# One more field looked up by one-hot matmul, the last one-hot chunk moved to the scalar engine, and the transposes of later tiles rescheduled

A Trainium2 kernel in raw Bass, reviewed for correctness before it was run.

## The reference

~~~python
import numpy as np
import jax
import jax.numpy as jnp
def _softmax(x, axis=-1):
    return jax.nn.softmax(x, axis=axis)
def _gelu(x):
    return jax.nn.gelu(x, approximate=True)
def _silu(x):
    return jax.nn.silu(x)
def _sigmoid(x):
    return jax.nn.sigmoid(x)
def _layernorm(x, axis=-1, eps=1e-05):
    m = jnp.mean(x, axis=axis, keepdims=True)
    v = jnp.var(x, axis=axis, keepdims=True)
    return (x - m) / jnp.sqrt(v + eps)
def _scatter_add(tgt, idx, src, axis=0):
    return tgt.at[idx].add(src)
def _segment_sum(src, seg, n):
    return jax.ops.segment_sum(src, seg, n)
kernel_name = 'mk_dlrm_tower_d1_rec_r8_a22263'
def setup_inputs(seed: int=0):
    np.random.seed(seed)
    _w = jnp.asarray
    def _rec_inputs():
        import jax
        import jax.numpy as jnp
        _tk = jax.random.key(seed)
        ids = jnp.stack([jax.random.randint(jax.random.fold_in(_tk, 200 + f), (512,), 0, v, jnp.int32) for f, v in enumerate([1250, 1000, 1250, 125000, 12500, 1000, 12500, 12500, 1250, 1250, 1250, 1000, 12500, 1250, 12500, 1250, 1000, 1000, 1250, 12500, 12500, 12500, 1000, 1250, 1000, 1000])], axis=1)
        tbl_0 = 0.05 * jax.random.normal(jax.random.fold_in(_tk, 500 + 0), (1250, 128), jnp.float32)
        tbl_1 = 0.05 * jax.random.normal(jax.random.fold_in(_tk, 500 + 1), (1000, 128), jnp.float32)
        tbl_2 = 0.05 * jax.random.normal(jax.random.fold_in(_tk, 500 + 2), (1250, 128), jnp.float32)
        tbl_3 = 0.05 * jax.random.normal(jax.random.fold_in(_tk, 500 + 3), (125000, 128), jnp.float32)
        tbl_4 = 0.05 * jax.random.normal(jax.random.fold_in(_tk, 500 + 4), (12500, 128), jnp.float32)
        tbl_5 = 0.05 * jax.random.normal(jax.random.fold_in(_tk, 500 + 5), (1000, 128), jnp.float32)
        tbl_6 = 0.05 * jax.random.normal(jax.random.fold_in(_tk, 500 + 6), (12500, 128), jnp.float32)
        tbl_7 = 0.05 * jax.random.normal(jax.random.fold_in(_tk, 500 + 7), (12500, 128), jnp.float32)
        tbl_8 = 0.05 * jax.random.normal(jax.random.fold_in(_tk, 500 + 8), (1250, 128), jnp.float32)
        tbl_9 = 0.05 * jax.random.normal(jax.random.fold_in(_tk, 500 + 9), (1250, 128), jnp.float32)
        tbl_10 = 0.05 * jax.random.normal(jax.random.fold_in(_tk, 500 + 10), (1250, 128), jnp.float32)
        tbl_11 = 0.05 * jax.random.normal(jax.random.fold_in(_tk, 500 + 11), (1000, 128), jnp.float32)
        tbl_12 = 0.05 * jax.random.normal(jax.random.fold_in(_tk, 500 + 12), (12500, 128), jnp.float32)
        tbl_13 = 0.05 * jax.random.normal(jax.random.fold_in(_tk, 500 + 13), (1250, 128), jnp.float32)
        tbl_14 = 0.05 * jax.random.normal(jax.random.fold_in(_tk, 500 + 14), (12500, 128), jnp.float32)
        tbl_15 = 0.05 * jax.random.normal(jax.random.fold_in(_tk, 500 + 15), (1250, 128), jnp.float32)
        tbl_16 = 0.05 * jax.random.normal(jax.random.fold_in(_tk, 500 + 16), (1000, 128), jnp.float32)
        tbl_17 = 0.05 * jax.random.normal(jax.random.fold_in(_tk, 500 + 17), (1000, 128), jnp.float32)
        tbl_18 = 0.05 * jax.random.normal(jax.random.fold_in(_tk, 500 + 18), (1250, 128), jnp.float32)
        tbl_19 = 0.05 * jax.random.normal(jax.random.fold_in(_tk, 500 + 19), (12500, 128), jnp.float32)
        tbl_20 = 0.05 * jax.random.normal(jax.random.fold_in(_tk, 500 + 20), (12500, 128), jnp.float32)
        tbl_21 = 0.05 * jax.random.normal(jax.random.fold_in(_tk, 500 + 21), (12500, 128), jnp.float32)
        tbl_22 = 0.05 * jax.random.normal(jax.random.fold_in(_tk, 500 + 22), (1000, 128), jnp.float32)
        tbl_23 = 0.05 * jax.random.normal(jax.random.fold_in(_tk, 500 + 23), (1250, 128), jnp.float32)
        tbl_24 = 0.05 * jax.random.normal(jax.random.fold_in(_tk, 500 + 24), (1000, 128), jnp.float32)
        tbl_25 = 0.05 * jax.random.normal(jax.random.fold_in(_tk, 500 + 25), (1000, 128), jnp.float32)
        _rk = jax.random.fold_in(_tk, 7)
        r_dense_features = -0.000520686 + 1.00062 * jax.random.normal(jax.random.fold_in(_rk, 101), (512, 128), jnp.float32)
        W_top1 = 0.0405887 * jax.random.normal(jax.random.fold_in(_tk, 801), (607, 512), jnp.float32)
        W_top2 = 0.0441942 * jax.random.normal(jax.random.fold_in(_tk, 802), (512, 256), jnp.float32)
        W_top3 = 0.0625 * jax.random.normal(jax.random.fold_in(_tk, 803), (256, 1), jnp.float32)
        b_top1 = jnp.zeros((512,), jnp.float32)
        b_top2 = jnp.zeros((256,), jnp.float32)
        return (r_dense_features, ids, tbl_0, tbl_1, tbl_2, tbl_3, tbl_4, tbl_5, tbl_6, tbl_7, tbl_8, tbl_9, tbl_10, tbl_11, tbl_12, tbl_13, tbl_14, tbl_15, tbl_16, tbl_17, tbl_18, tbl_19, tbl_20, tbl_21, tbl_22, tbl_23, tbl_24, tbl_25, W_top1, b_top1, W_top2, b_top2, W_top3)
    r_dense_features, ids, tbl_0, tbl_1, tbl_2, tbl_3, tbl_4, tbl_5, tbl_6, tbl_7, tbl_8, tbl_9, tbl_10, tbl_11, tbl_12, tbl_13, tbl_14, tbl_15, tbl_16, tbl_17, tbl_18, tbl_19, tbl_20, tbl_21, tbl_22, tbl_23, tbl_24, tbl_25, W_top1, b_top1, W_top2, b_top2, W_top3 = _rec_inputs()
    def _L0_rec_setup():
        import jax, jax.numpy as jnp
        import numpy as np
        F = 26
        N = F + 1
        _TRIU_I, _TRIU_J = np.triu_indices(N, k=1)
        key = jax.random.key(seed)
        k1, k2 = jax.random.split(key)
        B, D = (2048, 128)
        dense_features = jax.random.normal(k1, (B, D), dtype=jnp.float32)
        sparse_features = jax.random.normal(k2, (B, F, D), dtype=jnp.float32)
        return {'dense_features': dense_features, 'sparse_features': sparse_features}
    _L0_rec_all = _L0_rec_setup()
    _L0_rec_in = {k: v for k, v in _L0_rec_all.items() if k in ()}
    del _L0_rec_all
    return {'r_dense_features': r_dense_features, 'ids': ids, 'tbl_0': tbl_0, 'tbl_1': tbl_1, 'tbl_2': tbl_2, 'tbl_3': tbl_3, 'tbl_4': tbl_4, 'tbl_5': tbl_5, 'tbl_6': tbl_6, 'tbl_7': tbl_7, 'tbl_8': tbl_8, 'tbl_9': tbl_9, 'tbl_10': tbl_10, 'tbl_11': tbl_11, 'tbl_12': tbl_12, 'tbl_13': tbl_13, 'tbl_14': tbl_14, 'tbl_15': tbl_15, 'tbl_16': tbl_16, 'tbl_17': tbl_17, 'tbl_18': tbl_18, 'tbl_19': tbl_19, 'tbl_20': tbl_20, 'tbl_21': tbl_21, 'tbl_22': tbl_22, 'tbl_23': tbl_23, 'tbl_24': tbl_24, 'tbl_25': tbl_25, 'W_top1': W_top1, 'b_top1': b_top1, 'W_top2': W_top2, 'b_top2': b_top2, 'W_top3': W_top3}
def reference(r_dense_features, ids, tbl_0, tbl_1, tbl_2, tbl_3, tbl_4, tbl_5, tbl_6, tbl_7, tbl_8, tbl_9, tbl_10, tbl_11, tbl_12, tbl_13, tbl_14, tbl_15, tbl_16, tbl_17, tbl_18, tbl_19, tbl_20, tbl_21, tbl_22, tbl_23, tbl_24, tbl_25, W_top1, b_top1, W_top2, b_top2, W_top3):
    import jax
    import jax.numpy as jnp
    def _L0_rec_ref(dense_features, sparse_features):
        import jax, jax.numpy as jnp
        import numpy as np
        F = 26
        N = F + 1
        _TRIU_I, _TRIU_J = np.triu_indices(N, k=1)
        combined = jnp.concatenate([dense_features[:, None, :], sparse_features], axis=1)
        interactions = jnp.einsum('bnd,bmd->bnm', combined, combined)
        interactions_flat = interactions[:, _TRIU_I, _TRIU_J]
        return jnp.concatenate([dense_features, interactions_flat], axis=1)
    e = jnp.stack([tbl_0[ids[:, 0]], tbl_1[ids[:, 1]], tbl_2[ids[:, 2]], tbl_3[ids[:, 3]], tbl_4[ids[:, 4]], tbl_5[ids[:, 5]], tbl_6[ids[:, 6]], tbl_7[ids[:, 7]], tbl_8[ids[:, 8]], tbl_9[ids[:, 9]], tbl_10[ids[:, 10]], tbl_11[ids[:, 11]], tbl_12[ids[:, 12]], tbl_13[ids[:, 13]], tbl_14[ids[:, 14]], tbl_15[ids[:, 15]], tbl_16[ids[:, 16]], tbl_17[ids[:, 17]], tbl_18[ids[:, 18]], tbl_19[ids[:, 19]], tbl_20[ids[:, 20]], tbl_21[ids[:, 21]], tbl_22[ids[:, 22]], tbl_23[ids[:, 23]], tbl_24[ids[:, 24]], tbl_25[ids[:, 25]]], axis=1)
    z = _L0_rec_ref(r_dense_features, e)
    z = z.reshape(z.shape[0], -1)
    h = jnp.concatenate([z, r_dense_features], axis=1)
    h = jnp.maximum(h @ W_top1 + b_top1, 0.0)
    h = jnp.maximum(h @ W_top2 + b_top2, 0.0)
    y = h @ W_top3
    return y
_drawn_inputs = setup_inputs
def setup_inputs(seed=0):
    import zlib
    import numpy as np
    out = dict(_drawn_inputs(seed))
    spreads = {'b_top1': (0.0, 0.1), 'b_top2': (0.0, 0.1)}
    factors = {}
    for name, (base, spread) in spreads.items():
        noise = np.random.default_rng([zlib.crc32(name.encode()), seed]).standard_normal(out[name].shape)
        drawn = base * np.exp(spread * noise) if base else spread * noise
        out[name] = jnp.asarray(drawn.astype(out[name].dtype))
    for name, factor in factors.items():
        out[name] = (out[name] * factor).astype(out[name].dtype)
    return out
~~~

## The kernel before

This version passed the check below.

~~~python
from contextlib import ExitStack
import concourse.bass as bass
from concourse import mybir
F32 = mybir.dt.float32
F32R = mybir.dt.float32r
F16 = mybir.dt.float16
I32 = mybir.dt.int32
ALU = mybir.AluOpType
ACT = mybir.ActivationFunctionType
P = 128
Q = 32
NQ = P // Q
HALF = Q // 2
FIELDS = 26
N = FIELDS + 1
COLS = N - 1
RUN = -(-COLS // NQ)
FOUND = [1, 5, 11, 16, 17, 22, 25]
CHUNKS = 8
GROUPS = [(0, 2), (3, 3), (7, 4), (11, 1), (13, 4), (19, 4), (24, 1), (25, 1)]
NG = len(GROUPS)
GATHERED = [v - 1 for first, many in GROUPS for v in range(first, first + many) if v]
assert sorted(FOUND + GATHERED) == list(range(FIELDS))
AFTER_PICK = {3: [0, 1, 2], 4: [3, 4], 5: [5, 6, 7], 6: []}
AFTER_GRAMS = {0: [0, 1], 1: [0, 1], 2: [0, 1]}
AFTER_BLOCK = {0: [[2, 3], [4, 5], [6, 7], []], 1: [[2, 3], [4, 5], [6], [7]], 2: [[2], [3], [], []]}
AFTER_LAYERS = {0: [], 1: [], 2: [4, 5, 6, 7]}
def quadrant_columns(g):
    return min(RUN, COLS - RUN * g)
def pair_row(c, k):
    return c * N - c * (c + 1) // 2 + k - c - 1
def dlrm(nc, dense, ids, tables, w1, b1, w2, b2, w3, out):
    batch = dense.shape[0]
    tiles = batch // P
    n1, n2 = w1.shape[1], w2.shape[1]
    u1, u2 = n1 // P, n2 // P
    half = u1 // 2
    npair = N * (N - 1) // 2
    height = tables[FOUND[0]].shape[0] // CHUNKS
    ctx = ExitStack()
    with ctx:
        def sb(name, shape, dt=F32):
            return ctx.enter_context(nc.sbuf_tensor(name, shape, dt))
        def bank(name):
            return ctx.enter_context(nc.psum_tensor(name, [P, 512], F32))
        def sem(name):
            return ctx.enter_context(nc.semaphore(name))
        ids_sb = sb("ids_sb", [P, tiles, FIELDS], I32)
        ids16 = sb("ids16", [P, tiles, len(FOUND)], F16)
        dense_sb = sb("dense_sb", [P, tiles, P])
        rows = sb("rows", [P, tiles, len(GATHERED), P])
        vecs = sb("vecs", [P, tiles, P, N])
        dense_t = sb("dense_t", [P, tiles, P])
        pair_dots = sb("pair_dots", [P, RUN, P])
        h1 = sb("h1", [P, u1, P])
        h2 = sb("h2", [P, u2, P])
        y_sb = sb("y_sb", [P, tiles])
        row_int = sb("row_int", [P, CHUNKS], I32)
        row = sb("row", [P, CHUNKS])
        table = sb("table", [height, 2, CHUNKS * P])
        high = sb("high", [height, 2, CHUNKS * P], F32R)
        low = sb("low", [height, 2, CHUNKS * P], F32R)
        wanted = sb("wanted", [P, 2, batch], F16)
        onehot = sb("onehot", [height, 2, CHUNKS, batch], F32R)
        w_pair = sb("w_pair", [P, RUN, n1])
        w_dense = sb("w_dense", [P, n1])
        w_again = sb("w_again", [P, n1])
        w2_sb = sb("w2_sb", [P, u1, n2])
        w3_sb = sb("w3_sb", [P, u2])
        b1_sb = sb("b1_sb", [P, u1])
        b2_sb = sb("b2_sb", [P, u2])
        zero = sb("zero", [P, 1])
        ident = sb("ident", [P, P])
        ident16 = sb("ident16", [P, P], F16)
        turned = [bank(f"turned{i}") for i in range(2)]
        gram = [bank(f"gram{i}") for i in range(2)]
        acc = [bank(f"acc{i}") for i in range(2)]
        top = [bank(f"top{i}") for i in range(2)]
        sent_ids, picked = acc, top
        ids_loaded = sem("ids_loaded")
        dense_loaded = sem("dense_loaded")
        table_loaded = [sem(f"table_loaded{s}") for s in range(2)]
        w1_dense_loaded = sem("w1_dense_loaded")
        weights_loaded = sem("weights_loaded")
        gathered = {f: sem(f"gathered{f}") for f in GATHERED}
        zero_made = sem("zero_made")
        weights_cleared = sem("weights_cleared")
        weights_summed = sem("weights_summed")
        ident_cleared = sem("ident_cleared")
        ident_made = sem("ident_made")
        ident16_made = sem("ident16_made")
        row_int_made = sem("row_int_made")
        row_made = sem("row_made")
        ids16_made = sem("ids16_made")
        grams_cleared = sem("grams_cleared")
        ids_sent = sem("ids_sent")
        wanted_made = sem("wanted_made")
        high_made = sem("high_made")
        low_made = sem("low_made")
        onehot_made = sem("onehot_made")
        rows_picked = sem("rows_picked")
        picked_placed = sem("picked_placed")
        transposed = sem("transposed")
        placed = [sem(f"placed_from_bank{b}") for b in range(2)]
        gram_done = sem("gram_done")
        spread = [sem("spread_by_vector"), sem("spread_by_scalar")]
        layer1_done = sem("layer1_done")
        relu1 = [sem("relu1_by_scalar"), sem("relu1_by_vector")]
        layer2_done = sem("layer2_done")
        relu2 = [sem("relu2_by_scalar"), sem("relu2_by_vector")]
        layer3_done = sem("layer3_done")
        y_kept = sem("y_kept")
        stored = sem("stored")
        MISC = 4
        block = ctx.enter_context(nc.Block())
        @block.sync
        def _(sp):
            def load_table(m):
                if m >= 2:
                    sp.wait_ge(low_made, m - 1)
                sp.dma_start(table[:, m % 2, :], tables[FOUND[m]].rearrange("(p c) d -> p (c d)", c=CHUNKS)
                             ).then_inc(table_loaded[m % 2], 16)
            def load_pairs(columns):
                for c in columns:
                    g, j = c // RUN, c % RUN
                    r = P + pair_row(c, c + 1)
                    sp.dma_start(w_pair[Q * g + c + 1:Q * g + N, j, :],
                                 w1[r:r + N - 1 - c, :]).then_inc(weights_loaded, 16)
            sp.dma_start(ids_sb[:, :, :], ids.rearrange("(p t) f -> p t f", t=tiles)).then_inc(ids_loaded, 16)
            load_table(0)
            load_table(1)
            sp.dma_start(dense_sb[:, :, :], dense.rearrange("(p t) d -> p t d", t=tiles)).then_inc(dense_loaded, 16)
            sp.wait_ge(weights_cleared, 1)
            share = -(-COLS // (len(FOUND) - 2))
            for m in range(2, len(FOUND)):
                load_table(m)
                load_pairs(range(share * (m - 2), min(share * (m - 1), COLS)))
            sp.dma_start(w_dense[:, :], w1[0:P, :]).then_inc(w1_dense_loaded, 16)
            sp.dma_start(w_again[:, :], w1[P + npair:P + npair + P, :]).then_inc(w1_dense_loaded, 16)
            sp.dma_start(b1_sb[:, :], b1.rearrange("(u p) -> p u", p=P), allow_slow_non_contiguous=True
                         ).then_inc(weights_loaded, 16)
            sp.dma_start(b2_sb[:, :], b2.rearrange("(u p) -> p u", p=P), allow_slow_non_contiguous=True
                         ).then_inc(weights_loaded, 16)
            sp.dma_start(w3_sb[:, :], w3.rearrange("(u p) o -> p (u o)", p=P), allow_slow_non_contiguous=True
                         ).then_inc(weights_loaded, 16)
            sp.dma_start(w2_sb[:, :, :], w2.rearrange("(u p) n -> p u n", p=P)).then_inc(weights_loaded, 16)
            sp.wait_ge(y_kept, tiles)
            sp.dma_start(out.rearrange("(p t) o -> p (t o)", t=tiles), y_sb[:, :]).then_inc(stored, 16)
            sp.wait_ge(stored, 16)
        @block.gpsimd
        def _(pool):
            pool.memset(ident[:, :], 0.0).then_inc(ident_cleared, 1)
            pool.wait_ge(ident_cleared, 1)
            pool.affine_select(out=ident[:, :], in_=ident[:, :], compare_op=ALU.not_equal, fill=1.0, base=0,
                               pattern=[[-1, P]], channel_multiplier=1).then_inc(ident_made, 1)
            pool.iota(row_int[:, :], pattern=[[1, CHUNKS]], base=0,
                      channel_multiplier=CHUNKS).then_inc(row_int_made, 1)
            pool.wait_ge(ids_loaded, 16)
            for t in range(tiles):
                for n, f in enumerate(GATHERED):
                    if t:
                        pool.wait_ge(gathered[f], 16 * t)
                    pool.indirect_dma_start(
                        out=rows[:, t, n, :], out_offset=None, in_=tables[f],
                        in_offset=bass.IndirectOffsetOnAxis(ap=ids_sb[:, t, f:f + 1], axis=0),
                    ).then_inc(gathered[f], 16)
        def place(eng, copy, t, n):
            first, many = GROUPS[n]
            eng.wait_ge(transposed, t * NG + n + 1)
            src = turned[n % 2][:, 0:many * P].rearrange("d (n p) -> d n p", n=many)
            if first == 0:
                copy(dense_t[:, t, :], src[:, 0, :])
            copy(vecs[:, t, :, first:first + many].rearrange("d p n -> d n p"), src).then_inc(placed[n % 2], 1)
        def spread_columns(eng, copy, e, t):
            for h in range(2):
                eng.wait_ge(gram_done, t * 2 + h + 1)
                for q in (2 * e, 2 * e + 1):
                    src = gram[h][Q * q:Q * q + Q, 0:HALF * COLS].rearrange("k (p c) -> k c p", c=COLS)
                    for g in range(NQ):
                        w = quadrant_columns(g)
                        last = copy(pair_dots[Q * g:Q * g + Q, 0:w, Q * q + HALF * h:Q * q + HALF * h + HALF],
                                    src[:, RUN * g:RUN * g + w, :])
                last.then_inc(spread[e], 1)
        @block.vector
        def _(dve):
            dve.memset(zero[:, :], 0.0).then_inc(zero_made, 1)
            for h in range(2):
                dve.memset(gram[h][:, :], 0.0).then_inc(grams_cleared, 1)
            dve.wait_ge(ident_made, 1)
            dve.tensor_copy(ident16[:, :], ident[:, :]).then_inc(ident16_made, 1)
            dve.wait_ge(row_int_made, 1)
            dve.tensor_copy(row[:, :], row_int[:, :]).then_inc(row_made, 1)
            dve.wait_ge(ids_loaded, 16)
            for m, f in enumerate(FOUND):
                last = dve.tensor_copy(ids16[:, :, m], ids_sb[:, :, f])
            last.then_inc(ids16_made, 1)
            dve.wait_ge(row_made, 1)
            for m in range(len(FOUND)):
                dve.wait_ge(high_made, m + 1)
                if m >= 2:
                    dve.wait_ge(rows_picked, m - 1)
                dve.tensor_tensor(low[:, m % 2, :], table[:, m % 2, :], high[:, m % 2, :],
                                  ALU.subtract).then_inc(low_made, 1)
                dve.wait_ge(wanted_made, m + 1)
                for c in range(CHUNKS):
                    dve.tensor_scalar(onehot[:, m % 2, c, :], wanted[0:height, m % 2, :], row[0:height, c:c + 1],
                                      None, ALU.is_equal).then_inc(onehot_made, 1)
            dve.wait_ge(w1_dense_loaded, 32)
            dve.tensor_tensor(w_dense[:, :], w_dense[:, :], w_again[:, :], ALU.add).then_inc(weights_summed, 1)
            dve.wait_ge(weights_loaded, (MISC + COLS) * 16)
            def place_mine(t, groups):
                for n in groups:
                    if n % 2 == 0:
                        place(dve, dve.tensor_copy, t, n)
            for t in range(tiles):
                spread_columns(dve, dve.tensor_copy, 0, t)
                if t + 1 < tiles:
                    place_mine(t + 1, AFTER_GRAMS[t] + sum(AFTER_BLOCK[t], []))
                dve.wait_ge(layer1_done, t * 2 + 2)
                for u in range(half, u1):
                    last = dve.tensor_scalar(h1[:, u, :], acc[1][:, (u - half) * P:(u - half + 1) * P],
                                             b1_sb[:, u:u + 1], 0.0, ALU.add, ALU.max)
                last.then_inc(relu1[1], 1)
                dve.wait_ge(layer2_done, t * 2 + 2)
                dve.tensor_scalar(h2[:, 1, :], top[1][:, 0:P], b2_sb[:, 1:2], 0.0, ALU.add,
                                  ALU.max).then_inc(relu2[1], 1)
                dve.wait_ge(layer3_done, t + 1)
                dve.tensor_copy(y_sb[:, t:t + 1], top[0][:, P:P + 1]).then_inc(y_kept, 1)
                if t + 1 < tiles:
                    place_mine(t + 1, AFTER_LAYERS[t])
        @block.scalar
        def _(act):
            def copy(dst, src):
                return act.activation(dst, src, ACT.Copy)
            act.wait_ge(zero_made, 1)
            copy(w_pair[:, :, :].rearrange("p j n -> p (j n)"),
                 zero[:, 0:1].to_broadcast([P, RUN * n1])).then_inc(weights_cleared, 1)
            def place_picked(m):
                act.wait_ge(rows_picked, m + 1)
                v = FOUND[m] + 1
                copy(vecs[:, :, :, v].rearrange("d t p -> d (t p)"),
                     picked[m % 2][:, :]).then_inc(picked_placed, 1)
                for n in AFTER_PICK.get(m, []):
                    place(act, copy, 0, n)
            for m in range(len(FOUND)):
                act.wait_ge(ids_sent, m + 1)
                if m >= 2:
                    act.wait_ge(onehot_made, (m - 1) * CHUNKS)
                copy(wanted[:, m % 2, :], sent_ids[m % 2][:, :]).then_inc(wanted_made, 1)
                act.wait_ge(table_loaded[m % 2], m // 2 * 16 + 16)
                if m >= 2:
                    act.wait_ge(rows_picked, m - 1)
                copy(high[:, m % 2, :], table[:, m % 2, :]).then_inc(high_made, 1)
                if m >= 1:
                    place_picked(m - 1)
            place_picked(len(FOUND) - 1)
            act.wait_ge(weights_loaded, (MISC + COLS) * 16)
            def place_mine(t, groups):
                for n in groups:
                    if n % 2 == 1:
                        place(act, copy, t, n)
            for t in range(tiles):
                spread_columns(act, copy, 1, t)
                if t + 1 < tiles:
                    place_mine(t + 1, AFTER_GRAMS[t] + sum(AFTER_BLOCK[t][:half], []))
                act.wait_ge(layer1_done, t * 2 + 1)
                for u in range(half):
                    last = act.activation(h1[:, u, :], acc[0][:, u * P:(u + 1) * P], ACT.Relu,
                                          bias=b1_sb[:, u:u + 1])
                last.then_inc(relu1[0], 1)
                if t + 1 < tiles:
                    place_mine(t + 1, sum(AFTER_BLOCK[t][half:], []))
                act.wait_ge(layer2_done, t * 2 + 1)
                act.activation(h2[:, 0, :], top[0][:, 0:P], ACT.Relu, bias=b2_sb[:, 0:1]).then_inc(relu2[0], 1)
                if t + 1 < tiles:
                    place_mine(t + 1, AFTER_LAYERS[t])
        @block.tensor
        def _(pe):
            def send_ids(m):
                if m >= 2:
                    pe.wait_ge(wanted_made, m - 1)
                for t in range(tiles):
                    last = pe.matmul(sent_ids[m % 2][:, t * P:(t + 1) * P],
                                     ids16[:, t, m:m + 1].to_broadcast([P, P]), ident16[:, :], start=True, stop=True)
                last.then_inc(ids_sent, 1)
            def pick(m):
                pe.wait_ge(low_made, m + 1)
                if m >= 2:
                    pe.wait_ge(picked_placed, m - 1)
                for c in range(CHUNKS):
                    pe.wait_ge(onehot_made, m * CHUNKS + c + 1)
                    for part in (high, low):
                        last = pe.matmul(picked[m % 2][:, :], part[:, m % 2, c * P:(c + 1) * P],
                                         onehot[:, m % 2, c, :], start=(c == 0 and part is high),
                                         stop=(c == CHUNKS - 1 and part is low))
                last.then_inc(rows_picked, 1)
            def transposes(t, groups):
                for n in groups:
                    first, many = GROUPS[n]
                    if t or n >= 2:
                        pe.wait_ge(placed[n % 2], (t * NG + n) // 2)
                    for v in range(first, first + many):
                        if v == 0:
                            pe.wait_ge(dense_loaded, 16)
                            src = dense_sb[:, t, :]
                        else:
                            pe.wait_ge(gathered[v - 1], 16 * (t + 1))
                            src = rows[:, t, GATHERED.index(v - 1), :]
                        last = pe.transpose(turned[n % 2][:, (v - first) * P:(v - first + 1) * P], src, ident[:, :])
                    last.then_inc(transposed, 1)
            def grams(t):
                pe.wait_ge(picked_placed, len(FOUND))
                for b in range(2):
                    pe.wait_ge(placed[b], (t + 1) * NG // 2)
                if t:
                    for e in range(2):
                        pe.wait_ge(spread[e], t * 2)
                for h in range(2):
                    for m in range(HALF):
                        for q in range(NQ):
                            p = Q * q + HALF * h + m
                            last = pe.matmul(gram[h][Q * q:Q * q + N, m * COLS:(m + 1) * COLS],
                                             vecs[:, t, p, :], vecs[:, t, p, 0:COLS], start=True, stop=True)
                    last.then_inc(gram_done, 1)
            def layers(t):
                following = t + 1 < tiles
                if t:
                    pe.wait_ge(y_kept, t)
                for u in range(u1):
                    pe.matmul(acc[u // half][:, u % half * P:(u % half + 1) * P], w_dense[:, u * P:(u + 1) * P],
                              dense_t[:, t, :], start=(u % half == 0), stop=False, skip_group_check=True)
                if following:
                    transposes(t + 1, AFTER_GRAMS[t])
                for e in range(2):
                    pe.wait_ge(spread[e], t * 2 + 2)
                for u in range(u1):
                    for j in range(RUN):
                        k = Q * sum(j < quadrant_columns(g) for g in range(NQ))
                        last = pe.matmul(acc[u // half][:, u % half * P:(u % half + 1) * P],
                                         w_pair[0:k, j, u * P:(u + 1) * P], pair_dots[0:k, j, :],
                                         start=False, stop=(j == RUN - 1), skip_group_check=True)
                    if u % half == half - 1:
                        last.then_inc(layer1_done, 1)
                    if following:
                        transposes(t + 1, AFTER_BLOCK[t][u])
                def layer2(v, blocks):
                    for u in blocks:
                        last = pe.matmul(top[v][:, 0:P], w2_sb[:, u, v * P:(v + 1) * P], h1[:, u, :],
                                         start=(u == 0), stop=(u == u1 - 1))
                    return last
                pe.wait_ge(relu1[0], t + 1)
                for v in range(u2):
                    layer2(v, range(half))
                pe.wait_ge(relu1[1], t + 1)
                for v in range(u2):
                    layer2(v, range(half, u1)).then_inc(layer2_done, 1)
                for v in range(u2):
                    pe.wait_ge(relu2[v], t + 1)
                    last = pe.matmul(top[0][:, P:P + 1], h2[:, v, :], w3_sb[:, v:v + 1],
                                     start=(v == 0), stop=(v == u2 - 1))
                last.then_inc(layer3_done, 1)
                if following:
                    transposes(t + 1, AFTER_LAYERS[t])
            pe.wait_ge(ident16_made, 1)
            pe.wait_ge(ids16_made, 1)
            send_ids(0)
            for m in range(len(FOUND)):
                if m + 1 < len(FOUND):
                    send_ids(m + 1)
                pick(m)
                transposes(0, AFTER_PICK.get(m, []))
            pe.wait_ge(grams_cleared, 2)
            for t in range(tiles):
                grams(t)
                if t == 0:
                    pe.wait_ge(weights_summed, 1)
                    pe.wait_ge(weights_loaded, (MISC + COLS) * 16)
                layers(t)
def kernel(**inputs):
    import numpy as _np
    import concourse.bacc as _bacc
    from concourse.bass_utils import run_bass_kernel_spmd as _run
    nc = _bacc.Bacc("TRN2", target_bir_lowering=False, num_devices=1)
    arrays, args = {}, {}
    for name in inputs:
        a = _np.ascontiguousarray(inputs[name])
        arrays[f"in_{name}_dram"] = a
        args[name] = nc.dram_tensor(f"in_{name}_dram", a.shape, mybir.dt.from_np(a.dtype),
                                    kind="ExternalInput").ap()
    batch = inputs["r_dense_features"].shape[0]
    out = nc.dram_tensor("out_dram", (batch, 1), F32, kind="ExternalOutput").ap()
    dlrm(nc, args["r_dense_features"], args["ids"], [args[f"tbl_{f}"] for f in range(FIELDS)],
         args["W_top1"], args["b_top1"], args["W_top2"], args["b_top2"], args["W_top3"], out)
    r = _run(nc, [arrays], core_ids=[0])
    return r.results[0]["out_dram"]
~~~

## The change

Table 24, the last 1000-row table still fetched by indirect DMA, joins the fields that are picked on the tensor engine with one-hot matrices, so fewer rows are gathered. To relieve the vector engine, the scalar engine builds the eighth one-hot chunk as `relu(1 - |id - row|)`. Clearing `w_pair` moves behind the first table. The transposes and placements of tile 1 start right after the picks, and those of later tiles are spread more evenly, some between layer 2 and layer 3.

~~~diff
--- before.py
+++ after.py
@@ -14,18 +14,20 @@
 FIELDS = 26
 N = FIELDS + 1
 COLS = N - 1
 RUN = -(-COLS // NQ)
-FOUND = [1, 5, 11, 16, 17, 22, 25]
+FOUND = [1, 5, 11, 16, 17, 22, 24, 25]
 CHUNKS = 8
-GROUPS = [(0, 2), (3, 3), (7, 4), (11, 1), (13, 4), (19, 4), (24, 1), (25, 1)]
+GROUPS = [(0, 2), (3, 3), (7, 4), (11, 1), (13, 4), (19, 2), (21, 2), (24, 1)]
 NG = len(GROUPS)
 GATHERED = [v - 1 for first, many in GROUPS for v in range(first, first + many) if v]
 assert sorted(FOUND + GATHERED) == list(range(FIELDS))
-AFTER_PICK = {3: [0, 1, 2], 4: [3, 4], 5: [5, 6, 7], 6: []}
-AFTER_GRAMS = {0: [0, 1], 1: [0, 1], 2: [0, 1]}
-AFTER_BLOCK = {0: [[2, 3], [4, 5], [6, 7], []], 1: [[2, 3], [4, 5], [6], [7]], 2: [[2], [3], [], []]}
-AFTER_LAYERS = {0: [], 1: [], 2: [4, 5, 6, 7]}
+AFTER_PICK = {3: [0, 1], 4: [2, 3], 5: [4, 5], 6: [6, 7], 7: []}
+AFTER_PICKS = [0, 1, 2]
+AFTER_GRAMS = [[3], [0, 1], [0, 1]]
+AFTER_BLOCK = [[[4], [5], [6], []], [[2, 3], [4], [5], [6]], [[2], [3], [4], [5]]]
+AFTER_LAYER2 = [[7], [7], [6]]
+AFTER_LAYER3 = [[], [], [7]]
 def quadrant_columns(g):
     return min(RUN, COLS - RUN * g)
 def pair_row(c, k):
     return c * N - c * (c + 1) // 2 + k - c - 1
@@ -61,8 +63,11 @@
         high = sb("high", [height, 2, CHUNKS * P], F32R)
         low = sb("low", [height, 2, CHUNKS * P], F32R)
         wanted = sb("wanted", [P, 2, batch], F16)
         onehot = sb("onehot", [height, 2, CHUNKS, batch], F32R)
+        minus_row = sb("minus_row", [P, CHUNKS])
+        distance = sb("distance", [height, batch])
+        one = sb("one", [P, 1])
         w_pair = sb("w_pair", [P, RUN, n1])
         w_dense = sb("w_dense", [P, n1])
         w_again = sb("w_again", [P, n1])
         w2_sb = sb("w2_sb", [P, u1, n2])
@@ -97,8 +102,11 @@
         wanted_made = sem("wanted_made")
         high_made = sem("high_made")
         low_made = sem("low_made")
         onehot_made = sem("onehot_made")
+        minus_row_made = sem("minus_row_made")
+        distance_made = sem("distance_made")
+        last_chunk_made = sem("last_chunk_made")
         rows_picked = sem("rows_picked")
         picked_placed = sem("picked_placed")
         transposed = sem("transposed")
         placed = [sem(f"placed_from_bank{b}") for b in range(2)]
@@ -183,14 +191,16 @@
                 last.then_inc(spread[e], 1)
         @block.vector
         def _(dve):
             dve.memset(zero[:, :], 0.0).then_inc(zero_made, 1)
+            dve.memset(one[:, :], 1.0).then_inc(minus_row_made, 1)
             for h in range(2):
                 dve.memset(gram[h][:, :], 0.0).then_inc(grams_cleared, 1)
             dve.wait_ge(ident_made, 1)
             dve.tensor_copy(ident16[:, :], ident[:, :]).then_inc(ident16_made, 1)
             dve.wait_ge(row_int_made, 1)
             dve.tensor_copy(row[:, :], row_int[:, :]).then_inc(row_made, 1)
+            dve.tensor_scalar(minus_row[:, :], row_int[:, :], -1.0, None, ALU.mult).then_inc(minus_row_made, 1)
             dve.wait_ge(ids_loaded, 16)
             for m, f in enumerate(FOUND):
                 last = dve.tensor_copy(ids16[:, :, m], ids_sb[:, :, f])
             last.then_inc(ids16_made, 1)
@@ -201,9 +211,9 @@
                     dve.wait_ge(rows_picked, m - 1)
                 dve.tensor_tensor(low[:, m % 2, :], table[:, m % 2, :], high[:, m % 2, :],
                                   ALU.subtract).then_inc(low_made, 1)
                 dve.wait_ge(wanted_made, m + 1)
-                for c in range(CHUNKS):
+                for c in range(CHUNKS - 1):
                     dve.tensor_scalar(onehot[:, m % 2, c, :], wanted[0:height, m % 2, :], row[0:height, c:c + 1],
                                       None, ALU.is_equal).then_inc(onehot_made, 1)
             dve.wait_ge(w1_dense_loaded, 32)
             dve.tensor_tensor(w_dense[:, :], w_dense[:, :], w_again[:, :], ALU.add).then_inc(weights_summed, 1)
@@ -211,8 +221,9 @@
             def place_mine(t, groups):
                 for n in groups:
                     if n % 2 == 0:
                         place(dve, dve.tensor_copy, t, n)
+            place_mine(1, AFTER_PICKS)
             for t in range(tiles):
                 spread_columns(dve, dve.tensor_copy, 0, t)
                 if t + 1 < tiles:
                     place_mine(t + 1, AFTER_GRAMS[t] + sum(AFTER_BLOCK[t], []))
@@ -223,19 +234,18 @@
                 last.then_inc(relu1[1], 1)
                 dve.wait_ge(layer2_done, t * 2 + 2)
                 dve.tensor_scalar(h2[:, 1, :], top[1][:, 0:P], b2_sb[:, 1:2], 0.0, ALU.add,
                                   ALU.max).then_inc(relu2[1], 1)
+                if t + 1 < tiles:
+                    place_mine(t + 1, AFTER_LAYER2[t])
                 dve.wait_ge(layer3_done, t + 1)
                 dve.tensor_copy(y_sb[:, t:t + 1], top[0][:, P:P + 1]).then_inc(y_kept, 1)
                 if t + 1 < tiles:
-                    place_mine(t + 1, AFTER_LAYERS[t])
+                    place_mine(t + 1, AFTER_LAYER3[t])
         @block.scalar
         def _(act):
             def copy(dst, src):
                 return act.activation(dst, src, ACT.Copy)
-            act.wait_ge(zero_made, 1)
-            copy(w_pair[:, :, :].rearrange("p j n -> p (j n)"),
-                 zero[:, 0:1].to_broadcast([P, RUN * n1])).then_inc(weights_cleared, 1)
             def place_picked(m):
                 act.wait_ge(rows_picked, m + 1)
                 v = FOUND[m] + 1
                 copy(vecs[:, :, :, v].rearrange("d t p -> d (t p)"),
@@ -244,22 +254,34 @@
                     place(act, copy, 0, n)
             for m in range(len(FOUND)):
                 act.wait_ge(ids_sent, m + 1)
                 if m >= 2:
-                    act.wait_ge(onehot_made, (m - 1) * CHUNKS)
+                    act.wait_ge(onehot_made, (m - 1) * (CHUNKS - 1))
                 copy(wanted[:, m % 2, :], sent_ids[m % 2][:, :]).then_inc(wanted_made, 1)
                 act.wait_ge(table_loaded[m % 2], m // 2 * 16 + 16)
                 if m >= 2:
                     act.wait_ge(rows_picked, m - 1)
                 copy(high[:, m % 2, :], table[:, m % 2, :]).then_inc(high_made, 1)
+                act.wait_ge(minus_row_made, 2)
+                act.wait_ge(wanted_made, m + 1)
+                act.activation(distance[:, :], wanted[0:height, m % 2, :], ACT.Abs,
+                               bias=minus_row[0:height, CHUNKS - 1:CHUNKS]).then_inc(distance_made, 1)
+                act.wait_ge(distance_made, m + 1)
+                act.activation(onehot[:, m % 2, CHUNKS - 1, :], distance[:, :], ACT.Relu, scale=-1.0,
+                               bias=one[0:height, :]).then_inc(last_chunk_made, 1)
                 if m >= 1:
                     place_picked(m - 1)
+                else:
+                    act.wait_ge(zero_made, 1)
+                    copy(w_pair[:, :, :].rearrange("p j n -> p (j n)"),
+                         zero[:, 0:1].to_broadcast([P, RUN * n1])).then_inc(weights_cleared, 1)
             place_picked(len(FOUND) - 1)
             act.wait_ge(weights_loaded, (MISC + COLS) * 16)
             def place_mine(t, groups):
                 for n in groups:
                     if n % 2 == 1:
                         place(act, copy, t, n)
+            place_mine(1, AFTER_PICKS)
             for t in range(tiles):
                 spread_columns(act, copy, 1, t)
                 if t + 1 < tiles:
                     place_mine(t + 1, AFTER_GRAMS[t] + sum(AFTER_BLOCK[t][:half], []))
@@ -272,9 +294,9 @@
                     place_mine(t + 1, sum(AFTER_BLOCK[t][half:], []))
                 act.wait_ge(layer2_done, t * 2 + 1)
                 act.activation(h2[:, 0, :], top[0][:, 0:P], ACT.Relu, bias=b2_sb[:, 0:1]).then_inc(relu2[0], 1)
                 if t + 1 < tiles:
-                    place_mine(t + 1, AFTER_LAYERS[t])
+                    place_mine(t + 1, AFTER_LAYER2[t] + AFTER_LAYER3[t])
         @block.tensor
         def _(pe):
             def send_ids(m):
                 if m >= 2:
@@ -287,9 +309,12 @@
                 pe.wait_ge(low_made, m + 1)
                 if m >= 2:
                     pe.wait_ge(picked_placed, m - 1)
                 for c in range(CHUNKS):
-                    pe.wait_ge(onehot_made, m * CHUNKS + c + 1)
+                    if c < CHUNKS - 1:
+                        pe.wait_ge(onehot_made, m * (CHUNKS - 1) + c + 1)
+                    else:
+                        pe.wait_ge(last_chunk_made, m + 1)
                     for part in (high, low):
                         last = pe.matmul(picked[m % 2][:, :], part[:, m % 2, c * P:(c + 1) * P],
                                          onehot[:, m % 2, c, :], start=(c == 0 and part is high),
                                          stop=(c == CHUNKS - 1 and part is low))
@@ -353,23 +378,26 @@
                     layer2(v, range(half))
                 pe.wait_ge(relu1[1], t + 1)
                 for v in range(u2):
                     layer2(v, range(half, u1)).then_inc(layer2_done, 1)
+                if following:
+                    transposes(t + 1, AFTER_LAYER2[t])
                 for v in range(u2):
                     pe.wait_ge(relu2[v], t + 1)
                     last = pe.matmul(top[0][:, P:P + 1], h2[:, v, :], w3_sb[:, v:v + 1],
                                      start=(v == 0), stop=(v == u2 - 1))
                 last.then_inc(layer3_done, 1)
                 if following:
-                    transposes(t + 1, AFTER_LAYERS[t])
+                    transposes(t + 1, AFTER_LAYER3[t])
             pe.wait_ge(ident16_made, 1)
             pe.wait_ge(ids16_made, 1)
             send_ids(0)
             for m in range(len(FOUND)):
                 if m + 1 < len(FOUND):
                     send_ids(m + 1)
                 pick(m)
                 transposes(0, AFTER_PICK.get(m, []))
+            transposes(1, AFTER_PICKS)
             pe.wait_ge(grams_cleared, 2)
             for t in range(tiles):
                 grams(t)
                 if t == 0:
~~~

## The check

The check is the build for the chip, then a run in the instruction-level simulator with its race detector on. The run must end, and the outputs must be finite and agree with the reference within bounds. The ways it can end:

A. it passes
B. a data race: two accesses to the same memory (SBUF, PSUM or DRAM) that nothing orders, a PSUM bank conflict among them
C. a semaphore race: a wait that different increments can meet, or an increment or clear that is not ordered with a wait and can change what the wait sees
D. deadlock or hang: instructions wait on each other for ever, whether the build finds the cycle, the simulator stops, or the run times out
E. NaN or inf turns up in an output or on the way
F. wrong values: finite, but they differ from the reference by more than the check allows
G. a read of memory that was never written or still holds another tile's data, or an access out of bounds
H. the build refuses the kernel: no space, an operand or instruction that the hardware rules do not allow, or a check of the builder such as low-precision accumulation
I. the chip stops the program with an error

## The review, before the run

**Field bookkeeping.** `FOUND` now lists all eight 1000-row tables, so `height` is 125. The new `GROUPS` yield 18 gathered fields, and 18 + 8 = 26 satisfies the assert. `share` is ceil(26/6) = 5, so m = 2..7 load columns 0-4 up to 25. That is 26 loads plus 4, which matches `(MISC + COLS) * 16`. SBUF comes to about 184 KiB per partition, which fits.

**One-hot values.** `minus_row` is −(8p+c), and column 7 is the bias of `Abs`. Ids up to 999 are exact in fp16, so `distance` is an exact integer. `Relu` with scale −1 and bias 1 therefore gives exactly 1 or 0. The output is F32R, a dtype the scalar engine already writes for `high`.

**Scalar-engine hazards.**
- `wanted` to `distance` is covered by `act.wait_ge(wanted_made, m + 1)`, and `distance` to `Relu` by `act.wait_ge(distance_made, m + 1)`.
- `distance` has one slot. Before trip m+1 overwrites it, the engine waits for `wanted_made` ≥ m+2. That increment belongs to a copy issued after the `Relu` of trip m on the same in-order engine.
- `wanted[m%2]` is rewritten two trips later, after `onehot_made` ≥ (m−1)·7, which covers all seven vector reads of the old slot. The scalar engine's own read was already awaited through `distance_made`.
- `onehot[:, m%2, 7]` is rewritten only after `rows_picked` ≥ m−1, so the pick that read that slot is done.
- `minus_row_made` gets two increments, both from the vector engine in order, and the wait is for 2. That covers `one` and `minus_row`.

**Counts.** `onehot_made` rises 7 per field, 56 in all. `pick(7)` waits for at most 7·7+7 = 56, and `last_chunk_made` reaches 8. `grams` waits for `picked_placed` ≥ 8.

**Start-up.** The sync engine waits for `weights_cleared` before table 2. The clear now follows scalar trip 0, which needs the `minus_row` work and, of the sync engine's loads, only table 0 and the ids. Tables 0 and 1 are issued before that wait, so there is no cycle.

**Transposes, tile 0.** Groups 0-7 follow picks 3-6. Each `pick(m+1)` needs only the part of scalar trip m+1 before `place_picked(m)`. The waits `placed[b]` ≥ 1, 2, 3 are met one trip earlier.

**Transposes, tile 1 before the grams.**
- Groups 0 and 1 wait for `placed` ≥ 4, given by `place_picked(6)`.
- Group 2 waits for `placed[0]` ≥ 5, given by the vector engine's `place_mine(1, AFTER_PICKS)`. That sits behind weight loads that do not depend on these transposes.
- `placed[0]` changes incrementer from scalar to vector. The fifth increment follows `transposed` ≥ 9, which follows the tensor engine's wait for 4, so the increments are totally ordered.

**Transposes inside the tiles.** Every tile lists groups 0-7 once, in order, on all three engines.
- Tile 1: group 7 needs `placed[1]` ≥ 7. Groups 1, 3 and 5 are placed before `relu1[0]`.
- Tile 2: group 5 is placed after the scalar `relu1`, and group 7 needs 11 = 8+3.
- Tile 3: group 6 needs `placed[0]` ≥ 15 = 12+3. The vector engine places it after `relu2[1]`, so layer 3 is not held. Group 7 follows layer 3.
- The lists have three entries, and every use is guarded by `t + 1 < tiles` or `following`.

**PSUM.** `turned` is a bank pair of its own, and each rewrite waits for `placed`. `acc` and `top` change role only after `picked_placed` ≥ 8. Layer 3 still waits for `relu2[0]` before it writes `top[0]`.

**Least trusted place.** The vector engine's early write of `vecs[:, 1, :, 0:2]` is not ordered with the scalar write `vecs[:, :, :, 26]` of the last pick. The two touch disjoint elements whose address spans interleave. The earlier version already had vector and scalar writing interleaved columns of one tile with no order between them, and it passed.

A smaller doubt is whether the build accepts `ACT.Abs` and an int32 input to `tensor_scalar`. The Trainium skill's ScalarE page lists abs as a filler function in every table set, and its VectorE page says integer operands are converted to fp32.

Chances: A 89%, B 3%, C 2%, D 2%, E 0.5%, F 1%, G 0.5%, H 1.5%, I 0.5%.

Forecast: A.

## The result

The version passed the check.

## Why

The run ended with finite, agreeing outputs and no race reported. The reasons below come from the code; no slip named here was run.

**The last one-hot chunk.** The scalar engine forms `relu(1 - |id - row|)` in two steps. `act.wait_ge(wanted_made, m + 1)` orders its own copy before `Abs`, and `act.wait_ge(distance_made, m + 1)` orders `Abs` before `Relu`. The single `distance` buffer is written again in trip m+1 only after `wanted_made` reaches m+2, whose increment comes from a copy behind trip m's `Relu` on the same engine. Without the `distance_made` wait, `Relu` could read `distance` before `Abs` has landed.

Ids and rows stop at 999, so fp16 and fp32 hold them exactly. The result is 1 where they match and 0 elsewhere.

**The constants.** `minus_row_made` counts two vector-engine increments, `one` first and `minus_row` second. The wait is for 2. A wait for 1 would be met by the memset of `one` alone, and would leave `minus_row` ordered through the longer path: the vector engine computes it before the copies that raise `ids16_made`, and `ids_sent` follows that.

**The recount.** The vector engine now adds 7 to `onehot_made` per field, so eight fields give 56. The largest wait in `pick(7)` is 7·7 + 6 + 1 = 56, and chunk 7 has its own semaphore, `last_chunk_made`. Had the old `m * CHUNKS + c + 1` stayed for the first seven chunks, `pick(7)` would ask for 57 at its first chunk and never proceed. The scalar wait `(m - 1) * (CHUNKS - 1)` covers exactly the seven vector reads of the `wanted` slot about to be rewritten.

**Tile 1 before the grams.** In code order the tensor engine runs `transposes(1, AFTER_PICKS)` ahead of `grams(0)`. Group 2 needs `placed[0]` ≥ 5, that is four placements of tile 0 plus group 0 of tile 1. The vector engine supplies the fifth because `place_mine(1, AFTER_PICKS)` stands before `spread_columns` of tile 0. Placed after it, the vector engine would wait for `gram_done` while the tensor engine, still short of `grams(0)`, waited for `placed[0]`. That would be a deadlock.

**The later tiles.** Each of tiles 1 to 3 names groups 0 to 7 once, in order, on all three engines.
- Tile 1's group 7 needs `placed[1]` ≥ 7, and the scalar engine places groups 1, 3 and 5 before `relu1[0]`.
- Tile 2's group 7 needs 11, and group 5 is placed after `relu1[0]`, which layer 2 awaits anyway.
- Tile 3's group 6 needs `placed[0]` ≥ 15. Its own placement follows `relu2[1]`, so layer 3 is not held up.

**Interleaved `vecs` writes.** The vector engine may write columns 0 and 1 of tile 1 while the scalar engine writes column 26 of every tile. No semaphore orders the two, but they share no element. Tile 0, which `grams(0)` reads, is not touched by the early placement.

**The moved clear.** `weights_cleared` now follows scalar trip 0, which needs table 0 but not table 2. Tables 0 and 1 are issued before `sp.wait_ge(weights_cleared, 1)`.

The evidence is one pass of the whole version. It does not show how close any of these orders came to mattering, nor whether the change made the kernel faster.

## On a chip

The Trainium skill's "ScalarE: Activation LUTs" gives relu and abs a 1-ULP generation budget, so exact 0 and 1 from the scalar engine's chunk are not promised on a chip, though an error of that size would be negligible here. Nothing shown includes a chip run of this version, so its values and timing there are open.

## The review in hindsight

The forecast was right. The step that decided it was counting `placed` with numbers instead of trusting the new lists: "Group 2 waits for `placed[0]` ≥ 5, given by the vector engine's `place_mine(1, AFTER_PICKS)`", followed by the check that the weight loads this call sits behind do not depend on these transposes. That closed the one new place where the tensor engine depends on the vector engine before the grams.

The review also followed `onehot_made` to its end, 56 against 56, and found the order that protects the single `distance` buffer. Its least trusted place, the interleaved `vecs` writes, was weighed by element and by the earlier version's passing run.

One phrase is loose. For tile 0 it says the `placed` waits are "met one trip earlier". The placements of groups 0 and 1 come from `place_picked(3)`, which the scalar engine runs in its trip 4, after the part that `pick(4)` needs. The conclusion stands, because `place_picked(3)` needs only `pick(3)` and transposes already issued.

## What to carry to other kernels

When part of a counted loop moves to another engine, recount every wait on the old semaphore up to the last trip, and give the moved part its own semaphore. When work of a later tile is pulled ahead of a phase, check that each engine's matching step stands before that engine's first wait on the phase. A buffer with one slot needs a named order between its last read and its next write, even on a single engine.
